# A change to a kernel

A Trainium2 kernel in raw Bass. Each change is traced through the code before it is run; then its result is given, and at the end why.

## The inputs

From the reference program:

~~~python
kernel_name = 'mk_gnn_preln_d2_gnn_r32_af7b15'
~~~

The reference program's inputs, by name, type and shape:

~~~text
x: float32 [3125, 256]
src: int32 [53125]
dst: int32 [53125]
edge_type_2: int32 [53125]
edge_weight: float32 [53125]
L0_gnn_w1: float32 [256, 256]
L0_gnn_gamma1: float32 [256]
L0_gnn_beta1: float32 [256]
L0_gnn_w2: float32 [256, 256]
L0_gnn_eps_weight: float32 [1]
L0_gnn_gamma_h: float32 [256]
L0_gnn_beta_h: float32 [256]
L1_gnn_W_rel: float32 [2, 256, 256]
L1_gnn_b_rel: float32 [2, 256]
L1_gnn_W_ih: float32 [1024, 256]
L1_gnn_b_ih: float32 [1024]
L1_gnn_b_hh: float32 [1024]
L1_gnn_W1: float32 [128, 256]
L1_gnn_b1: float32 [128]
L1_gnn_W2: float32 [128, 128]
L1_gnn_b2: float32 [128]
L1_gnn_W3: float32 [256, 128]
L1_gnn_b3: float32 [256]
~~~

## The kernel

This version passes the check below. Parts that the changes do not touch are left out, as marked.

~~~python
from contextlib import ExitStack
import numpy as np
import concourse.bass as bass
from concourse import mybir
F32 = mybir.dt.float32
BF16 = mybir.dt.bfloat16
I32 = mybir.dt.int32
ALU = mybir.AluOpType
ACT = mybir.ActivationFunctionType
AX_X = mybir.AxisListType.X
ds = bass.ds
P = 128
N = 3125
D = 256
E = 53125
CH = 13
G = 32
GP = G + 2
EG = CH * P
NPAD = G * EG - E
T = 25
TB = 5
NB = T // TB
BN = TB * P
NP = T * P
RUNS = G // 2
BLK = 196
LAST = N - (RUNS - 1) * BLK
HB = BLK // 2
LASTH = LAST - HB
WW = 408
WN = 8
AGW = WW * WN
EPS = 1e-5
assert NPAD >= 0 and RUNS * BLK >= N and AGW >= N + P and T * P >= N
assert GP * CH >= G * CH
COLS = {}
_at = 0
for _name, _n in (
    ("w1", 2 * D), ("w2", 2 * D), ("wrel", 4 * D), ("wih", 2 * 6 * P), ("m1", 2 * P), ("m2", P), ("m3", D),
    ("g1", 2), ("be1", 2), ("gh", 2), ("beh", 2), ("brel", 4), ("bih", 6), ("bhh", 6), ("b1", 1), ("b2", 1),
    ("eps", 1), ("brow", 2 * D), ("b3", D), ("ident", P), ("iota", WW), ("lim", G),
):
    COLS[_name] = (_at, _at + _n)
    _at += _n
NCOLS = _at
class Steps:
    def __init__(self, eng, sem):
        self.eng, self.sem, self.base, self.n = eng, sem, 0, 0
    def mark(self, ins):
        ins.then_inc(self.sem, 1)
        self.n += 1
    def sync(self):
        self.eng.wait_ge(self.sem, self.base + self.n)
    def enter(self, turn, per):
        self.before = self.base + self.n
        self.per = per
        self.base, self.n = turn * per + self.before, 0
    def leave(self, turns):
        assert self.n == self.per, (self.n, self.per)
        self.base, self.n = self.before + turns * self.per, 0
def wait_alone(eng, sem, value):
    eng.wait_ge(sem, value)
    eng.nop(nofuse=True)
def build(nc, x, edges, weights, firsts, params, out):
    tab = nc.dram_tensor("ln_table", (NP, D), F32, kind="Internal").ap()
    mtab = nc.dram_tensor("message_table", (2 * NP, D), F32, kind="Internal").ap()
    x1d = nc.dram_tensor("layer0_out", (NP, D), F32, kind="Internal").ap()
    with ExitStack() as ctx:
        def sb(name, shape, dt=F32):
            return ctx.enter_context(nc.sbuf_tensor(name, shape, dt))
        def sem(name):
            return ctx.enter_context(nc.semaphore(name))
        ps = ctx.enter_context(nc.psum_tensor("ps", [P, 8, 512], F32))
        par = sb("par", [P, NCOLS])
        xh = sb("xh", [P, T, D])
        h0 = sb("h0", [P, T, D])
        h0t = sb("h0t", [P, 2, NP])
        nodes = sb("nodes", [P, 2, AGW])
        deg = sb("deg", [P, AGW])
        msg = sb("msg", [P, 2 * CH, D])
        oh = sb("oh", [P, 2 * CH, P])
        ohb = sb("ohb", [P, 2 * CH, P], BF16)
        ed = sb("ed", [P, GP, 3, CH], I32)
# ... lines 85 to 87 left out
        bi = sb("bi", [P, GP], I32)
        ones = sb("ones", [P, P], BF16)
        onef = sb("onef", [P, 1])
# ... lines 91 to 98 left out
        tmp = sb("tmp", [P, G * CH])
        tmp2 = sb("tmp2", [P, G * CH])
        cnt = sb("cnt", [P, 4])
        badi = sb("badi", [1, 1], I32)
# ... lines 103 to 110 left out
        at = 0
        def view(n, parts=P):
            nonlocal at
            at += n
            return flat[0:parts, at - n:at]
        gat = view(6 * BLK).rearrange("p (k n) -> p k n", k=6)
        cc = view(6 * BLK).rearrange("p (k h n) -> p k h n", k=3, h=2)
        mm1, mm2 = view(BLK), view(BLK)
        at = 8 * BN
        xb = view(2 * D, HB).rearrange("p (a d) -> p a d", a=2)
        ost = view(2 * D, HB).rearrange("p (a d) -> p a d", a=2)
        def col(name):
            return par[:, COLS[name][0]:COLS[name][1]]
        w1 = col("w1").rearrange("p (i o) -> p i o", i=2)
        w2 = col("w2").rearrange("p (i o) -> p i o", i=2)
        wrel = col("wrel").rearrange("p (r i o) -> p r i o", r=2, i=2)
        wih = col("wih").rearrange("p (i k o) -> p i k o", i=2, k=6)
        m1 = col("m1").rearrange("p (i o) -> p i o", i=2)
        m2, m3 = col("m2"), col("m3")
        brel = col("brel").rearrange("p (r h) -> p r h", r=2)
        brow = col("brow").rearrange("p (r d) -> p r d", r=2)
        ident, iota = col("ident"), col("iota")
        s_x = [sem(f"s_xin{b}") for b in range(NB)]
        s_par, s_edge = sem("s_par"), sem("s_edge")
        s_dve, s_act = sem("s_dve"), sem("s_act")
        s_const = sem("s_const")
        s_var, s_std, s_rstd, s_h0, s_tab = (sem(n) for n in ("s_var", "s_std", "s_rstd", "s_h0", "s_tab"))
        s_tr, s_h0t = sem("s_tr"), sem("s_h0t")
        s_st = [sem(f"s_st{h}") for h in range(2)]
        s_oh = [sem(f"s_oh{h}") for h in range(2)]
# ... lines 141 to 143 left out
        s_cnt, s_cntp, s_flag = sem("s_cnt"), sem("s_cntp"), sem("s_flag")
# ... lines 145 to 150 left out
        s_y = [sem(f"s_y{k}") for k in range(2)]
# ... lines 152 to 160 left out
        def branch(eng, general, ordered):
            eng.wait_ge(s_flag, 1)
            outside = eng.value_load(badi[0:1, 0:1], min_val=0, max_val=1 << 17)
            with eng.If(outside > 0):
                general()
            with eng.Else():
                ordered()
        def windows(eng, layer, group, window=None):
            with eng.Fori(0, T) as w:
                if window:
                    window(w)
                with eng.Fori(0, G) as g:
                    group(w, g, w * G + g + layer * T * G)
        block = ctx.enter_context(nc.Block())
        @block.sync
        def _(sp):
            for b in range(NB):
                sp.dma_start(xh[:, b * TB:(b + 1) * TB, :],
                             x[b * BN:(b + 1) * BN, :].rearrange("(t p) d -> p t d", p=P)).then_inc(s_x[b], 16)
            for b in range(NB):
                sp.wait_ge(s_h0, b + 1)
                sp.dma_start(tab[b * BN:(b + 1) * BN, :].rearrange("(t p) d -> p t d", p=P),
                             h0[:, b * TB:(b + 1) * TB, :]).then_inc(s_tab, 16)
            with sp.Fori(0, NB) as b:
                sp.wait_ge(s_x1, b + 1)
                sp.dma_start(x1d[ds(b * BN, BN), :].rearrange("(t p) d -> p t d", p=P),
                             xh[:, ds(b * TB, TB), :]).then_inc(s_x1d, 16)
                sp.wait_ge(s_m, (b + 1) * TB)
                for r in range(2):
                    sp.dma_start(mtab[ds(b * BN + r * NP, BN), :].rearrange("(t p) d -> p t d", p=P),
                                 mst[:, :, r, :]).then_inc(s_mtab, 16)
            def load_rows(n):
                sp.wait_ge(ms["out"], n)
                sp.dma_start(xb[:, :, :], x1d[ds(n * BLK, BLK), :].rearrange("(a p) d -> p a d", p=HB)
                             ).then_inc(ms["xb"], 16)
            sp.wait_ge(s_x1d, 16 * NB)
            with sp.Fori(0, RUNS - 1) as n:
                load_rows(n)
                sp.wait_ge(ms["out"], n + 1)
                sp.dma_start(out[ds(n * BLK, BLK), :].rearrange("(a p) d -> p a d", p=HB),
                             ost[:, :, :]).then_inc(ms["st0"], 16)
            load_rows(RUNS - 1)
            sp.wait_ge(ms["out"], RUNS)
            at = (RUNS - 1) * BLK
            sp.dma_start(out[at:at + HB, :], ost[:, 0, :]).then_inc(ms["st1"], 16)
            sp.dma_start(out[at + HB:N, :], ost[0:LASTH, 1, :]).then_inc(ms["st1"], 16)
            sp.wait_ge(ms["st0"], 16 * (RUNS - 1))
            sp.wait_ge(ms["st1"], 32)
        @block.gpsimd
        def _(pool):
            pool.memset(ones[:, :], 1.0)
            pool.memset(onef[:, :], 1.0)
            pool.memset(epsc[:, :], EPS)
            pool.memset(nodes[:, :, :], 0.0)
            pool.memset(deg[:, :], 0.0).then_inc(s_const, 1)
            def gathers(h, turn, table, row, written):
                pool.wait_ge(*written)
                wait_alone(pool, s_st[h], turn + 1)
                for c in range(CH):
                    pool.indirect_dma_start(
                        msg[:, h * CH + c, :], None, table,
                        bass.IndirectOffsetOnAxis(ap=st[:, h, row, c:c + 1], axis=0)
                    ).then_inc(s_slot[h * CH + c], 16)
            def gather_all(layer, table, written):
                def group(w, g, t):
                    pool.wait_ge(*written)
                    wait_alone(pool, g_st, t + 1)
                    for c in range(CH):
                        pool.indirect_dma_start(
                            msg[:, c, :], None, table,
                            bass.IndirectOffsetOnAxis(ap=st[:, 0, layer, c:c + 1], axis=0)).then_inc(g_slot[c], 16)
                windows(pool, layer, group)
            def gather_runs(layer, table, written):
                with pool.Fori(0, RUNS) as i:
                    for h in range(2):
                        gathers(h, i + (RUNS + 1 - h) * layer, table, layer, written)
            for layer, table, written in ((0, tab, (s_tab, 16 * NB)), (1, mtab, (s_mtab, 32 * NB))):
                branch(pool, lambda: gather_all(layer, table, written), lambda: gather_runs(layer, table, written))
        @block.tensor
        def _(pe):
            pe.wait_ge(s_par, 16)
            for t in range(T):
                if t % TB == 0:
                    pe.wait_ge(s_h0, t // TB + 1)
                if t >= 2:
                    pe.wait_ge(s_h0t, t - 1)
                for h in range(2):
                    last = pe.transpose(ps[:, 3 + t % 2, h * P:(h + 1) * P], h0[:, t, h * P:(h + 1) * P], ident)
                last.then_inc(s_tr, 1)
            pe.wait_ge(s_const, 1)
            def products(h, turn, layer, chunks):
                if chunks[0] == 0:
                    pe.wait_ge(s_oh[h], turn + (1 - h) * layer + 1)
                    pe.wait_ge(s_add[h], turn)
                last = chunk_products(h, layer, chunks, s_slot, turn * 16 + 16)
                if chunks[-1] == CH - 1:
                    last.then_inc(s_sum[h], 1)
# ... lines 258 to 269 left out
            def sum_all(layer):
                def group(w, g, t):
                    pe.wait_ge(g_oh, t + 1)
                    pe.wait_ge(g_add, t)
                    chunk_products(0, layer, range(CH), g_slot, t * 16 + 16).then_inc(g_sum, 1)
                windows(pe, layer, group)
            def z_mm(n, w):
                pe.wait_ge(zs["yb"], n + 1)
                pe.wait_ge(zs["cp"], n)
                for o in range(2):
                    for i in range(2):
                        last = pe.matmul(ps[:, 2, o * BLK:o * BLK + w], w1[:, i, o * P:(o + 1) * P], yb[:, i, 0:w],
                                         start=(i == 0), stop=(i == 1), skip_group_check=True)
                last.then_inc(zs["mm"], 1)
            early, late = list(range(6)), list(range(6, CH))
            def edge_loop(layer, dense):
                o = layer * RUNS
                full = early + late
                products(0, o, layer, full)
                products(1, o, layer, full)
                products(0, 1 + o, layer, full)
                with pe.Fori(1, RUNS - 1) as i:
                    dense(i - 1, BLK, lambda part: products(1, i + o, layer, part), i + o + 1, None)
                    products(0, i + o + 1, layer, full)
                dense(RUNS - 2, BLK, lambda part: products(1, RUNS - 1 + o, layer, part), RUNS + o, None)
                dense(RUNS - 1, LAST, None, RUNS + o, RUNS + o)
            def dense0(n, w, more, added_a, added_b):
                if more:
                    more(early)
                z_mm(n, w)
                if more:
                    more(late)
            def count_outside():
                pe.wait_ge(s_cnt, 1)
                pe.matmul(ps[0:1, 5, 0:1], cnt[:, 2:3], onef[:, :], start=True, stop=True).then_inc(s_cntp, 1)
            count_outside()
            def general0():
                sum_all(0)
                with pe.Fori(0, RUNS - 1) as n:
                    z_mm(n, BLK)
                z_mm(RUNS - 1, LAST)
            branch(pe, general0, lambda: edge_loop(0, dense0))
            def w2_mm(n, turn, k, w):
                pe.wait_ge(s_hr, n + 1)
                pe.wait_ge(s_y[k], turn)
                for o in range(2):
                    for i in range(2):
                        last = pe.matmul(ps[:, 6 + k, o * BLK:o * BLK + w], w2[:, i, o * P:(o + 1) * P],
                                         nodes[:, i, ds(n * BLK, w)], start=(i == 0), stop=(i == 1),
                                         skip_group_check=True)
                last.then_inc(s_w2[k], 1)
# ... lines 321 to 325 left out
            def to_nodes(b):
                pe.wait_ge(s_r, b + 1)
                pe.wait_ge(s_h1t, b)
                for t in range(TB):
                    for h in range(2):
                        last = pe.transpose(ps[:, 3 + t // 2, (t % 2) * D + h * P:(t % 2) * D + (h + 1) * P],
                                            r_sb[:, h, t * P:(t + 1) * P], ident)
                last.then_inc(s_ta, 1)
            def to_features(b):
                pe.wait_ge(s_h1, b + 1)
                pe.wait_ge(s_x1, b + 1)
                for t in range(TB):
                    for h in range(2):
                        last = pe.transpose(ps[:, 3 + t // 2, (t % 2) * D + h * P:(t % 2) * D + (h + 1) * P],
                                            h1[:, t, h * P:(h + 1) * P], ident)
                last.then_inc(s_tb, 1)
            def first_mm(b):
                pe.wait_ge(s_h1t, b + 1)
                k = 0
                for r in range(2):
                    for o in range(2):
                        for c in range(2):
                            pe.wait_ge(s_hid, b * 8 + (k - 1 if k >= 2 else 0))
                            for i in range(2):
                                last = pe.matmul(ps[:, 6 + k % 2, 0:BN // 2], wrel[:, r, i, o * P:(o + 1) * P],
# ... lines 351 to 354 left out
            def second_mm(b, tiles):
                pe.wait_ge(s_hid, b * 8 + 8)
                for t in tiles:
                    pe.wait_ge(s_l2a, b * TB + (t - 1 if t >= 2 else 0))
                    for r in range(2):
                        for i in range(2):
                            last = pe.matmul(ps[:, t % 2, r * D:(r + 1) * D], hid[:, r, i, t * P:(t + 1) * P],
                                             wrel[:, r, i, :], start=(i == 0), stop=(i == 1), skip_group_check=True)
                    last.then_inc(s_l2, 1)
# ... lines 364 to 373 left out
            def dense1(n, w, more, added_a, added_b):
# ... lines 375 to 397 left out
                pe.matmul(ps[:, 2, BLK:BLK + w], m2, mm1[:, 0:w], start=True, stop=True,
                          skip_group_check=True).then_inc(ms["w2"], 1)
                if more:
                    more([9, 10, 11, 12])
# ... lines 402 to 404 left out
                pe.matmul(ps[0:w - HB, 6, D:2 * D], mm2[:, HB:w], m3, start=True, stop=True,
                          skip_group_check=True).then_inc(ms["w3"], 1)
            def general1():
                sum_all(1)
                pe.wait_ge(g_add, 2 * T * G)
                with pe.Fori(0, RUNS - 1) as n:
                    dense1(n, BLK, None, None, None)
                dense1(RUNS - 1, LAST, None, None, None)
            branch(pe, general1, lambda: edge_loop(1, dense1))
        @block.scalar
        def _(act):
            act.dma_start(ed[:, :, :, :], edges).then_inc(s_edge, 16)
            act.dma_start(bi[:, :], firsts).then_inc(s_edge, 16)
            act.dma_start(ew[:, :, :], weights).then_inc(s_edge, 16)
            act.dma_start(par[:, :], params).then_inc(s_par, 16)
            act.wait_ge(s_const, 1)
            def spread(b, k, var, done, count):
                act.wait_ge(var, count)
                act.activation(lm[:, k, 3, :], lm[:, k, 2, :], ACT.Sqrt, bias=epsc[:, 0:1]).then_inc(done, 1)
            def normal0(b):
                act.wait_ge(s_rstd, b + 1)
                for t in range(TB):
                    last = act.activation(h0[:, b * TB + t, :], xh[:, b * TB + t, :], ACT.Relu,
                                          bias=lm[:, b, 5, t:t + 1], scale=lm[:, b, 4, t:t + 1])
                last.then_inc(s_h0, 1)
            spread(0, 0, s_var, s_std, 1)
            for b in range(NB):
                if b + 1 < NB:
                    spread(b + 1, b + 1, s_var, s_std, b + 2)
                normal0(b)
            act.wait_ge(s_par, 16)
            for t in range(T):
                act.wait_ge(s_tr, t + 1)
                act.activation(h0t[:, :, t * P:(t + 1) * P],
                               ps[:, 3 + t % 2, 0:2 * P].rearrange("p (h n) -> p h n", h=2), ACT.Copy,
                               scale=col("eps")[:, 0:1]).then_inc(s_h0t, 1)
            def z_act(n, w):
                act.wait_ge(zs["degm"], n + 1)
                act.activation(deg[:, ds(n * BLK, w)], deg[:, ds(n * BLK, w)], ACT.Sqrt).then_inc(zs["degs"], 1)
                act.wait_ge(zs["mm"], n + 1)
                act.activation(nodes[:, :, ds(n * BLK, w)],
                               ps[:, 2, 0:2 * BLK].rearrange("p (h n) -> p h n", h=2)[:, :, 0:w],
                               ACT.Copy).then_inc(zs["cp"], 1)
            with act.Fori(0, RUNS - 1) as n:
                z_act(n, BLK)
            z_act(RUNS - 1, LAST)
            def bn_std(k):
                act.wait_ge(s_bnv[k], 1)
                act.activation(bns[:, k, 0, :], bnv[:, k, :, 1], ACT.Sqrt, bias=epsc[:, 0:1]).then_inc(s_bnd[k], 1)
            bn_std(0)
            act.wait_ge(s_bn[0], 1)
            def relu_z(n, w):
                for h in range(2):
                    last = act.activation(nodes[:, h, ds(n * BLK, w)], nodes[:, h, ds(n * BLK, w)], ACT.Relu,
                                          bias=bns[:, 0, 3, h:h + 1], scale=bns[:, 0, 2, h:h + 1])
                last.then_inc(s_hr, 1)
            with act.Fori(0, RUNS - 1) as n:
                relu_z(n, BLK)
            relu_z(RUNS - 1, LAST)
            bn_std(1)
            act.wait_ge(s_bn[1], 1)
            def relu_y(b):
                act.wait_ge(s_ta, b)
                for h in range(2):
                    last = act.activation(r_sb[:, h, :], nodes[:, h, ds(b * BN, BN)], ACT.Relu,
                                          bias=bns[:, 1, 3, h:h + 1], scale=bns[:, 1, 2, h:h + 1])
                last.then_inc(s_r, 1)
            def normal1(b, tiles):
                if tiles[0] == 0:
                    act.wait_ge(s_rstd1, b + 1)
                    act.wait_ge(s_tb, b)
                for t in tiles:
                    last = act.activation(h1[:, t, :], xh[:, ds(b * TB + t, 1), :].rearrange("p a d -> p (a d)"),
                                          ACT.Relu, bias=lm[:, 0, 5, t:t + 1], scale=lm[:, 0, 4, t:t + 1])
                if tiles[-1] == TB - 1:
                    last.then_inc(s_h1, 1)
            def hidden(b, ks):
                for k in ks:
                    r, o, c = k // 4, k // 2 % 2, k % 2
                    act.wait_ge(s_l1, b * 8 + k + 1)
                    act.activation(hid[:, r, o, c * (BN // 2):(c + 1) * (BN // 2)], ps[:, 6 + k % 2, 0:BN // 2],
                                   ACT.Relu, bias=brel[:, r, o:o + 1]).then_inc(s_hid, 1)
            def message_relu(b):
                for t in range(TB):
                    act.wait_ge(s_l2a, b * TB + t + 1)
                    act.activation(mst[:, t, :, :], mst[:, t, :, :], ACT.Relu).then_inc(s_m, 1)
            relu_y(0)
            spread(0, 0, s_var1, s_std1, 1)
            normal1(0, list(range(TB)))
            with act.Fori(0, NB - 1) as b:
                relu_y(b + 1)
                hidden(b, [0, 1, 2, 3, 4, 5])
                spread(b + 1, 0, s_var1, s_std1, b + 2)
                hidden(b, [6])
                normal1(b + 1, [0, 1, 2])
                hidden(b, [7])
                normal1(b + 1, [3, 4])
                message_relu(b)
            hidden(NB - 1, list(range(8)))
            message_relu(NB - 1)
            def mlp_act(n, w):
                act.wait_ge(ms["gmm"], n + 1)
                for k in range(6):
                    last = act.activation(gat[:, k, 0:w], ps[:, 3 + k // 2, (k % 2) * BLK:(k % 2) * BLK + w],
                                          ACT.Tanh if k in (2, 3) else ACT.Sigmoid, bias=bg[:, k:k + 1])
                last.then_inc(ms["gact"], 1)
                act.wait_ge(ms["c"], n + 1)
                act.activation(cc[:, 1, :, 0:w], cc[:, 0, :, 0:w], ACT.Tanh).then_inc(ms["tc"], 1)
                act.wait_ge(ms["w1"], n + 1)
                act.activation(mm1[:, 0:w], ps[:, 2, 0:w], ACT.Relu, bias=col("b1")).then_inc(ms["a1"], 1)
                act.wait_ge(ms["w2"], n + 1)
                act.activation(mm2[:, 0:w], ps[:, 2, BLK:BLK + w], ACT.Relu, bias=col("b2")).then_inc(ms["a2"], 1)
            with act.Fori(0, RUNS - 1) as n:
                mlp_act(n, BLK)
            mlp_act(RUNS - 1, LAST)
        @block.vector
        def _(dve):
            own = Steps(dve, s_dve)
            dve.wait_ge(s_edge, 48)
            dve.scalar_tensor_tensor(out=ed[:, :, 1, :], in0=ed[:, :, 1, :], scalar=float(NP), in1=ed[:, :, 0, :],
                                     op0=ALU.mult, op1=ALU.add)
            own.mark(dve.tensor_tensor(ed[:, :, 2, :].bitcast(F32), ed[:, :, 2, :],
                                       bi[:, :].rearrange("p (g o) -> p g o", o=1).broadcast_to([P, GP, CH]),
                                       ALU.subtract))
            dve.wait_ge(s_const, 1)
            def row_moments(k, var):
                me, mo, ve, vo = lst[:, :, 1], lst[:, :, 4], lst[:, :, 2], lst[:, :, 5]
                own.sync()
                dve.tensor_tensor(lm[:, k, 0, :], me, mo, ALU.add)
                dve.tensor_tensor(lm[:, k, 1, :], me, mo, ALU.subtract)
                own.mark(dve.tensor_tensor(lm[:, k, 2, :], ve, vo, ALU.add))
                own.sync()
                dve.tensor_scalar(lm[:, k, 0, :], lm[:, k, 0, :], 0.5, None, ALU.mult)
                own.mark(dve.scalar_tensor_tensor(out=lm[:, k, 1, :], in0=lm[:, k, 1, :], scalar=D / 4.0,
                                                  in1=lm[:, k, 1, :], op0=ALU.mult, op1=ALU.mult))
                own.sync()
                own.mark(dve.tensor_tensor(lm[:, k, 2, :], lm[:, k, 2, :], lm[:, k, 1, :], ALU.add))
                own.sync()
                dve.tensor_scalar(lm[:, k, 2, :], lm[:, k, 2, :], 1.0 / D, None, ALU.mult).then_inc(var, 1)
            def row_scales(k, std, count, done):
                dve.wait_ge(std, count)
                own.mark(dve.reciprocal(lm[:, k, 4, :], lm[:, k, 3, :]))
                own.sync()
                dve.scalar_tensor_tensor(out=lm[:, k, 5, :], in0=lm[:, k, 0, :], scalar=-1.0, in1=lm[:, k, 4, :],
                                         op0=ALU.mult, op1=ALU.mult).then_inc(done, 1)
            for b in range(NB):
                dve.wait_ge(s_x[b], 16)
                for t in range(TB):
                    last = dve.bn_stats(lst[:, t, :], xh[:, b * TB + t, :])
                own.mark(last)
                row_moments(b, s_var)
                if b >= 1:
                    row_scales(b - 1, s_std, b, s_rstd)
            row_scales(NB - 1, s_std, NB, s_rstd)
            def stage(h, turn, g, layer):
                if layer == 0:
                    dve.tensor_copy(stw[:, h, :], ew[:, ds(g, 1), :].rearrange("p a c -> p (a c)"))
                dve.tensor_copy(st[:, h, :, :], ed[:, ds(g, 1), :, :].rearrange("p a k c -> p (a k) c")
                                ).then_inc(s_st[h], 1)
                dve.wait_ge(s_st[h], turn + (1 - h) * layer + 1)
                one_hots(h, layer).then_inc(s_oh[h], 1)
            def one_hots(h, layer):
                rel = st[:, h, 2, :].bitcast(F32)
                for c in range(CH):
                    k = h * CH + c
                    if layer == 0:
                        dve.tensor_scalar(oh[:, k, :], iota[:, 0:P], rel[:, c:c + 1], stw[:, h, c:c + 1],
                                          ALU.is_equal, ALU.mult)
                        last = dve.tensor_scalar(ohb[:, k, :], iota[:, 0:P], rel[:, c:c + 1], None, ALU.is_equal)
                    else:
                        last = dve.tensor_scalar(oh[:, k, :], iota[:, 0:P], rel[:, c:c + 1], None, ALU.is_equal)
                return last
            def add(h, turn, g, layer):
                dve.wait_ge(s_sum[h], turn + 1)
                base = dve.value_load(bi[0:1, ds(g, 1)], min_val=0, max_val=N - 1)
                dve.wait_ge(s_add[1 - h], turn + h)
                if layer == 0:
                    dve.tensor_tensor(deg[:, ds(base, P)], deg[:, ds(base, P)], ps[:, h, 2 * P:3 * P], ALU.add)
                win = nodes[:, :, ds(base, P)]
                dve.tensor_tensor(win, win, ps[:, h, 0:2 * P].rearrange("p (h n) -> p h n", h=2), ALU.add
                                  ).then_inc(s_add[h], 1)
            def z_in(n, w, general=False):
                dve.wait_ge(zs["mm"], n)
                if general:
                    dve.wait_ge(g_add, T * G)
                elif w == BLK:
                    dve.wait_ge(s_add[0], n + 2)
                else:
                    dve.wait_ge(s_add[1], RUNS)
                dve.tensor_tensor(yb[:, :, 0:w], nodes[:, :, ds(n * BLK, w)], h0t[:, :, ds(n * BLK, w)],
                                  ALU.add).then_inc(zs["yb"], 1)
                d = deg[:, ds(n * BLK, w)]
                dve.tensor_scalar(d, d, 1.0, None, ALU.max).then_inc(zs["degm"], 1)
            def z_out(n, w, general=False):
                wait_alone(dve, zs["degs"], n + 1)
                d = deg[:, ds(n * BLK, w)]
                dve.reciprocal(d, d)
                wait_alone(dve, zs["cp"], n + 1)
                for h in range(2):
                    last = dve.bn_stats(zst[:, h, ds(n, 1), :].rearrange("p a s -> p (a s)"),
                                        nodes[:, h, ds(n * BLK, w)])
                last.then_inc(zs["st"], 1)
            def edge_loop(layer, before, after, per):
                o = layer * RUNS
                stage(0, o, 0, layer)
                stage(1, o, 1, layer)
                add(0, o, 0, layer)
                stage(0, 1 + o, 2, layer)
                add(1, o, 1, layer)
                stage(1, 1 + o, 3, layer)
                add(0, 1 + o, 2, layer)
                stage(0, 2 + o, 4, layer)
                with dve.Fori(1, RUNS - 1) as i:
                    own.enter(i - 1, per)
                    before(i - 1, BLK)
                    add(1, i + o, i * 2 + 1, layer)
                    stage(1, i + o + 1, i * 2 + 3, layer)
                    after(i - 1, BLK)
                    add(0, i + o + 1, i * 2 + 2, layer)
                    stage(0, i + o + 2, i * 2 + 4, layer)
                    own.leave(RUNS - 2)
                before(RUNS - 2, BLK)
                add(1, RUNS - 1 + o, G - 1, layer)
                after(RUNS - 2, BLK)
                before(RUNS - 1, LAST)
                after(RUNS - 1, LAST)
            def general(layer, before, after):
                at_branch = own.base, own.n
                dve.memset(woff[:, :], -float(P)).then_inc(g_off, 1)
                def window(w):
                    dve.wait_ge(g_off, w + layer * (T + 1) + 1)
                    dve.tensor_scalar(woff[:, :], woff[:, :], float(P), None, ALU.add).then_inc(g_off, 1)
                    wait_alone(dve, g_off, w + layer * (T + 1) + 2)
                def group(w, g, t):
                    dve.tensor_copy(stw[:, 0, :], ew[:, ds(g, 1), :].rearrange("p a c -> p (a c)"))
                    dve.scalar_tensor_tensor(
                        out=st[:, 0, 2, :].bitcast(F32),
                        in0=ed[:, ds(g, 1), 2, :].rearrange("p a c -> p (a c)").bitcast(F32), scalar=woff[:, 0:1],
                        in1=bi[:, ds(g, 1)].broadcast_to([P, CH]), op0=ALU.subtract, op1=ALU.add)
                    dve.tensor_copy(st[:, 0, 0:2, :], ed[:, ds(g, 1), 0:2, :].rearrange("p a k c -> p (a k) c")
                                    ).then_inc(g_st, 1)
                    dve.wait_ge(g_st, t + 1)
                    one_hots(0, layer).then_inc(g_oh, 1)
                    dve.wait_ge(g_sum, t + 1)
                    if layer == 0:
                        d = deg[:, ds(w * P, P)]
                        dve.tensor_tensor(d, d, ps[:, 0, 2 * P:3 * P], ALU.add)
                    win = nodes[:, :, ds(w * P, P)]
                    dve.tensor_tensor(win, win, ps[:, 0, 0:2 * P].rearrange("p (h n) -> p h n", h=2), ALU.add
                                      ).then_inc(g_add, 1)
                    wait_alone(dve, g_add, t + 1)
                windows(dve, layer, group, window)
                with dve.Fori(0, RUNS - 1) as n:
                    own.enter(n, layer)
                    before(n, BLK, True)
                    after(n, BLK, True)
                    own.leave(RUNS - 1)
                before(RUNS - 1, LAST, True)
                after(RUNS - 1, LAST, True)
                own.base, own.n = at_branch
            def outside():
                rel = ed[:, 0:G, 2, :].bitcast(F32)
                t1 = tmp[:, :].rearrange("p (g c) -> p g c", g=G)
                t2 = tmp2[:, :].rearrange("p (g c) -> p g c", g=G)
                own.mark(dve.tensor_scalar(t1, rel, 0.0, None, ALU.is_lt))
                own.sync()
                own.mark(dve.scalar_tensor_tensor(out=t2, in0=rel, scalar=float(P - 1), in1=t1, op0=ALU.is_gt,
                                                  op1=ALU.add))
                own.sync()
                dve.reduce_sum(cnt[:, 0:1], tmp2[:, :], axis=AX_X)
                own.mark(dve.tensor_tensor(tmp[:, 0:G], bi[:, 0:G], col("lim"), ALU.is_lt))
                own.sync()
                own.mark(dve.reduce_sum(cnt[:, 1:2], tmp[:, 0:G], axis=AX_X))
                own.sync()
                dve.tensor_tensor(cnt[:, 2:3], cnt[:, 0:1], cnt[:, 1:2], ALU.add).then_inc(s_cnt, 1)
                dve.wait_ge(s_cntp, 1)
                dve.tensor_scalar(badi[:, :], ps[0:1, 5, 0:1], -float(NPAD), None, ALU.add).then_inc(s_flag, 1)
                for b in range(NB):
                    sl = slice(b * TB, (b + 1) * TB)
                    last = dve.tensor_tensor(xh[:, sl, :], xh[:, sl, :], h0[:, sl, :], ALU.add)
                own.mark(last)
                own.mark(dve.tensor_tensor(bg[:, :], col("bih"), col("bhh"), ALU.add))
            dve.wait_ge(s_par, 16)
            outside()
            own.sync()
            branch(dve, lambda: general(0, z_in, z_out), lambda: edge_loop(0, z_in, z_out, 0))
            dve.wait_ge(zs["st"], RUNS)
            def bn_scales(k, stats, gamma, beta):
                own.sync()
                for h in range(2):
                    last = dve.bn_aggr(bnv[:, k, h, :], stats[:, h, :, :].rearrange("p r s -> p (r s)"))
                last.then_inc(s_bnv[k], 1)
                dve.wait_ge(s_bnd[k], 1)
                own.mark(dve.reciprocal(bns[:, k, 1, :], bns[:, k, 0, :]))
                own.sync()
                own.mark(dve.tensor_tensor(bns[:, k, 2, :], bns[:, k, 1, :], gamma, ALU.mult))
                own.sync()
                own.mark(dve.tensor_tensor(bns[:, k, 1, :], bnv[:, k, :, 0], bns[:, k, 2, :], ALU.mult))
                own.sync()
                dve.tensor_tensor(bns[:, k, 3, :], beta, bns[:, k, 1, :], ALU.subtract).then_inc(s_bn[k], 1)
            bn_scales(0, zst, col("g1"), col("be1"))
            def y_out(n, turn, k, w):
                dve.wait_ge(s_w2[k], turn + 1)
                y = nodes[:, :, ds(n * BLK, w)]
                d = deg[:, ds(n * BLK, w)]
                last = None
                for h in range(2):
                    last = dve.tensor_tensor(nodes[:, h, ds(n * BLK, w)], ps[:, 6 + k, h * BLK:h * BLK + w], d,
                                             ALU.mult)
                last.then_inc(s_y[k], 1)
                wait_alone(dve, s_y[k], turn + 1)
                for h in range(2):
                    last = dve.bn_stats(yst[:, h, ds(n, 1), :].rearrange("p a s -> p (a s)"),
                                        nodes[:, h, ds(n * BLK, w)])
                own.mark(last)
            with dve.Fori(0, RUNS // 2 - 1) as j:
                own.enter(j, 2)
                for k in range(2):
# ... lines 723 to 742 left out
            def features(b):
                dve.wait_ge(s_tb, b + 1)
                for t, k, bank in banks:
                    last = dve.tensor_copy(
                        h1t[:, :, t * P:(t + k) * P].rearrange("p h (t n) -> p t h n", t=k),
                        ps[:, bank, 0:k * D].rearrange("p (t h n) -> p t h n", t=k, h=2))
                last.then_inc(s_h1t, 1)
            def message_bias(b, tiles):
                if tiles[0] == 0:
                    dve.wait_ge(s_mtab, b * 32)
                for t in tiles:
                    dve.wait_ge(s_l2, b * TB + t + 1)
                    dve.tensor_tensor(mst[:, t, :, :], ps[:, t % 2, :].rearrange("p (r d) -> p r d", r=2), brow,
                                      ALU.add).then_inc(s_l2a, 1)
            residual(0)
            features(0)
            with dve.Fori(0, NB - 1) as b:
# ... lines 760 to 764 left out
                own.leave(NB - 1)
            dve.wait_ge(s_r, NB)
            own.mark(dve.memset(nodes[:, :, :], 0.0))
            message_bias(NB - 1, list(range(TB)))
            def mlp_in(n, w, general=False):
                dve.wait_ge(ms["gact"], n + 1)
                dve.tensor_tensor(cc[:, 0, :, 0:w], gat[:, 0:2, 0:w], gat[:, 2:4, 0:w], ALU.mult
                                  ).then_inc(ms["c"], 1)
                dve.wait_ge(ms["tc"], n + 1)
                dve.tensor_tensor(cc[:, 2, :, 0:w], gat[:, 4:6, 0:w], cc[:, 1, :, 0:w], ALU.mult
                                  ).then_inc(ms["hn"], 1)
            def mlp_out(n, w, general=False):
                dve.wait_ge(ms["w3"], n + 1)
                dve.wait_ge(ms["xb"], n * 16 + 16)
# ... lines 779 to 788 left out
def kernel(**inputs):
# ... lines 790 to 792 left out
    def chunks(a, fill):
        full = np.full(GP * EG, fill, a.dtype)
        full[:E] = a
        return full.reshape(GP, CH, P).transpose(2, 0, 1)
    edges = np.stack([chunks(g["src"], 0), chunks(g["edge_type_2"], 0), chunks(g["dst"], -1)], axis=2)
    firsts = np.zeros(GP, np.int32)
    firsts[:G] = g["dst"][::EG]
    def halves(w):
        return np.ascontiguousarray(w.T).reshape(-1, P, w.shape[0]).transpose(1, 0, 2).reshape(P, -1)
    def cols(v):
        return v.reshape(-1, P).T
    used = [0, 1, 4, 5, 6, 7]
    wih = g["L1_gnn_W_ih"].reshape(8, P, D)[used].reshape(6 * P, D)
    pieces = {
# ... lines 807 to 810 left out
        "gh": cols(g["L0_gnn_gamma_h"]), "beh": cols(g["L0_gnn_beta_h"]), "brel": cols(g["L1_gnn_b_rel"]),
        "bih": cols(g["L1_gnn_b_ih"])[:, used], "bhh": cols(g["L1_gnn_b_hh"])[:, used],
        "b1": cols(g["L1_gnn_b1"]), "b2": cols(g["L1_gnn_b2"]),
        "eps": np.broadcast_to(g["L0_gnn_eps_weight"][None], (P, 1)),
        "brow": np.broadcast_to(g["L1_gnn_b_rel"].reshape(1, -1), (P, 2 * D)),
        "b3": np.broadcast_to(g["L1_gnn_b3"][None], (P, D)),
        "ident": np.eye(P, dtype=np.float32),
        "iota": np.broadcast_to(np.arange(WW, dtype=np.float32), (P, WW)),
        "lim": np.broadcast_to(np.array([max(k - 1, 0) // 2 * BLK for k in range(G)], np.float32), (P, G)),
    }
    params = np.zeros((P, NCOLS), np.float32)
    for name, (a, b) in COLS.items():
        params[:, a:b] = pieces[name]
    x = np.zeros((NP, D), np.float32)
    x[:N] = g["x"]
    arrays = {
        "x": x,
        "edges": np.ascontiguousarray(edges.astype(np.int32)),
        "weights": np.ascontiguousarray(chunks(g["edge_weight"], 0)),
        "firsts": np.ascontiguousarray(np.broadcast_to(firsts, (P, GP))),
        "params": params,
    }
    nc = _bacc.Bacc("TRN2", target_bir_lowering=False, num_devices=1)
    args = [nc.dram_tensor("in_" + n, a.shape, mybir.dt.from_np(a.dtype), kind="ExternalInput").ap()
            for n, a in arrays.items()]
    out = nc.dram_tensor("out", (N, D), F32, kind="ExternalOutput").ap()
    build(nc, *args, out)
    r = _run(nc, [{"in_" + n: a for n, a in arrays.items()}], core_ids=[0])
    return r.results[0]["out"]
~~~

## The check

Each version is built for the chip and then run in the instruction-level simulator with its race detector on. The run must end, and the outputs must be finite and agree with the reference within bounds. A version can fail by a data race, a semaphore race, a deadlock, NaN or inf, wrong values, a read of memory that it has not written, or a refusal by the build. The simulator fills memory that was never written with NaN and refuses most reads of bytes that still belong to an earlier tile. The race detector takes semaphore waits and drains, with what follows from them, as order. Queue order serves between TensorE's matmuls and transposes, except in the row-tile case below; on another engine it does not order a compute instruction's write after an earlier compute instruction's read, whatever the distance. It also counts as data races, when nothing orders them, two engines on one PSUM bank and 32-partition quadrant, reads included; two matmuls from different row tiles of one tiling mode into one bank and quadrant; and two Pool instructions in which different Q7 cores both read or both write the same 16 partitions, the cores being counted from each operand's start partition. A wait on an engine's compute instruction covers its earlier compute instructions. Most reads of SBUF or PSUM bytes last written under another tensor's name are refused, padding included.

## Change 1, to the kernel above

~~~diff
--- before.py
+++ after.py
@@ -28,22 +28,23 @@
 LAST = N - (RUNS - 1) * BLK
 HB = BLK // 2
 LASTH = LAST - HB
-WW = 408
-WN = 8
-AGW = WW * WN
+AGW = N + P + 11
 EPS = 1e-5
 assert NPAD >= 0 and RUNS * BLK >= N and AGW >= N + P and T * P >= N
 assert GP * CH >= G * CH
-COLS = {}
-_at = 0
-for _name, _n in (
+EARLY = (("eps", 1), ("ident", P), ("iota", P), ("lim", G), ("bih", 6), ("bhh", 6))
+LATE = (
     ("w1", 2 * D), ("w2", 2 * D), ("wrel", 4 * D), ("wih", 2 * 6 * P), ("m1", 2 * P), ("m2", P), ("m3", D),
-    ("g1", 2), ("be1", 2), ("gh", 2), ("beh", 2), ("brel", 4), ("bih", 6), ("bhh", 6), ("b1", 1), ("b2", 1),
-    ("eps", 1), ("brow", 2 * D), ("b3", D), ("ident", P), ("iota", WW), ("lim", G),
-):
-    COLS[_name] = (_at, _at + _n)
-    _at += _n
-NCOLS = _at
+    ("g1", 2), ("be1", 2), ("gh", 2), ("beh", 2), ("brel", 4), ("b1", 1), ("b2", 1), ("brow", 2 * D), ("b3", D),
+)
+def columns(names):
+    out, at = {}, 0
+    for name, n in names:
+        out[name] = (at, at + n)
+        at += n
+    return out, at
+EARLY_COLS, NEARLY = columns(EARLY)
+LATE_COLS, NLATE = columns(LATE)
 class Steps:
     def __init__(self, eng, sem):
         self.eng, self.sem, self.base, self.n = eng, sem, 0, 0
@@ -62,7 +63,7 @@
 def wait_alone(eng, sem, value):
     eng.wait_ge(sem, value)
     eng.nop(nofuse=True)
-def build(nc, x, edges, weights, firsts, params, out):
+def build(nc, x, edges, weights, firsts, early, late, out):
     tab = nc.dram_tensor("ln_table", (NP, D), F32, kind="Internal").ap()
     mtab = nc.dram_tensor("message_table", (2 * NP, D), F32, kind="Internal").ap()
     x1d = nc.dram_tensor("layer0_out", (NP, D), F32, kind="Internal").ap()
@@ -72,7 +73,8 @@
         def sem(name):
             return ctx.enter_context(nc.semaphore(name))
         ps = ctx.enter_context(nc.psum_tensor("ps", [P, 8, 512], F32))
-        par = sb("par", [P, NCOLS])
+        early_sb = sb("early_sb", [P, NEARLY])
+        late_sb = sb("late_sb", [P, NLATE])
         xh = sb("xh", [P, T, D])
         h0 = sb("h0", [P, T, D])
         h0t = sb("h0t", [P, 2, NP])
@@ -120,7 +122,9 @@
         xb = view(2 * D, HB).rearrange("p (a d) -> p a d", a=2)
         ost = view(2 * D, HB).rearrange("p (a d) -> p a d", a=2)
         def col(name):
-            return par[:, COLS[name][0]:COLS[name][1]]
+            if name in EARLY_COLS:
+                return early_sb[:, slice(*EARLY_COLS[name])]
+            return late_sb[:, slice(*LATE_COLS[name])]
         w1 = col("w1").rearrange("p (i o) -> p i o", i=2)
         w2 = col("w2").rearrange("p (i o) -> p i o", i=2)
         wrel = col("wrel").rearrange("p (r i o) -> p r i o", r=2, i=2)
@@ -130,8 +134,8 @@
         brel = col("brel").rearrange("p (r h) -> p r h", r=2)
         brow = col("brow").rearrange("p (r d) -> p r d", r=2)
         ident, iota = col("ident"), col("iota")
-        s_x = [sem(f"s_xin{b}") for b in range(NB)]
-        s_par, s_edge = sem("s_par"), sem("s_edge")
+        s_xin = [sem(f"s_xin{b}") for b in range(NB)]
+        s_par, s_late, s_edge = sem("s_par"), sem("s_late"), sem("s_edge")
         s_dve, s_act = sem("s_dve"), sem("s_act")
         s_const = sem("s_const")
         s_var, s_std, s_rstd, s_h0, s_tab = (sem(n) for n in ("s_var", "s_std", "s_rstd", "s_h0", "s_tab"))
@@ -176,7 +180,9 @@
         def _(sp):
             for b in range(NB):
                 sp.dma_start(xh[:, b * TB:(b + 1) * TB, :],
-                             x[b * BN:(b + 1) * BN, :].rearrange("(t p) d -> p t d", p=P)).then_inc(s_x[b], 16)
+                             x[b * BN:(b + 1) * BN, :].rearrange("(t p) d -> p t d", p=P)).then_inc(s_xin[b], 16)
+            sp.wait_ge(s_xin[NB - 1], 16)
+            sp.dma_start(late_sb[:, :], late).then_inc(s_late, 16)
             for b in range(NB):
                 sp.wait_ge(s_h0, b + 1)
                 sp.dma_start(tab[b * BN:(b + 1) * BN, :].rearrange("(t p) d -> p t d", p=P),
@@ -211,7 +217,6 @@
             pool.memset(ones[:, :], 1.0)
             pool.memset(onef[:, :], 1.0)
             pool.memset(epsc[:, :], EPS)
-            pool.memset(nodes[:, :, :], 0.0)
             pool.memset(deg[:, :], 0.0).then_inc(s_const, 1)
             def gathers(h, turn, table, row, written):
                 pool.wait_ge(*written)
@@ -238,6 +243,9 @@
                 branch(pool, lambda: gather_all(layer, table, written), lambda: gather_runs(layer, table, written))
         @block.tensor
         def _(pe):
+            pe.wait_ge(s_const, 1)
+            pe.wait_ge(s_cnt, 1)
+            pe.matmul(ps[0:1, 5, 0:1], cnt[:, 2:3], onef[:, :], start=True, stop=True).then_inc(s_cntp, 1)
             pe.wait_ge(s_par, 16)
             for t in range(T):
                 if t % TB == 0:
@@ -247,7 +255,7 @@
                 for h in range(2):
                     last = pe.transpose(ps[:, 3 + t % 2, h * P:(h + 1) * P], h0[:, t, h * P:(h + 1) * P], ident)
                 last.then_inc(s_tr, 1)
-            pe.wait_ge(s_const, 1)
+            pe.wait_ge(s_late, 16)
             def products(h, turn, layer, chunks):
                 if chunks[0] == 0:
                     pe.wait_ge(s_oh[h], turn + (1 - h) * layer + 1)
@@ -299,10 +307,6 @@
                 z_mm(n, w)
                 if more:
                     more(late)
-            def count_outside():
-                pe.wait_ge(s_cnt, 1)
-                pe.matmul(ps[0:1, 5, 0:1], cnt[:, 2:3], onef[:, :], start=True, stop=True).then_inc(s_cntp, 1)
-            count_outside()
             def general0():
                 sum_all(0)
                 with pe.Fori(0, RUNS - 1) as n:
@@ -416,7 +420,7 @@
             act.dma_start(ed[:, :, :, :], edges).then_inc(s_edge, 16)
             act.dma_start(bi[:, :], firsts).then_inc(s_edge, 16)
             act.dma_start(ew[:, :, :], weights).then_inc(s_edge, 16)
-            act.dma_start(par[:, :], params).then_inc(s_par, 16)
+            act.dma_start(early_sb[:, :], early).then_inc(s_par, 16)
             act.wait_ge(s_const, 1)
             def spread(b, k, var, done, count):
                 act.wait_ge(var, count)
@@ -451,6 +455,7 @@
             def bn_std(k):
                 act.wait_ge(s_bnv[k], 1)
                 act.activation(bns[:, k, 0, :], bnv[:, k, :, 1], ACT.Sqrt, bias=epsc[:, 0:1]).then_inc(s_bnd[k], 1)
+            act.wait_ge(s_late, 16)
             bn_std(0)
             act.wait_ge(s_bn[0], 1)
             def relu_z(n, w):
@@ -491,15 +496,20 @@
             relu_y(0)
             spread(0, 0, s_var1, s_std1, 1)
             normal1(0, list(range(TB)))
-            with act.Fori(0, NB - 1) as b:
-                relu_y(b + 1)
+            relu_y(1)
+            def message_turn(b, ahead):
                 hidden(b, [0, 1, 2, 3, 4, 5])
                 spread(b + 1, 0, s_var1, s_std1, b + 2)
                 hidden(b, [6])
                 normal1(b + 1, [0, 1, 2])
                 hidden(b, [7])
                 normal1(b + 1, [3, 4])
+                if ahead:
+                    relu_y(b + 2)
                 message_relu(b)
+            with act.Fori(0, NB - 2) as b:
+                message_turn(b, True)
+            message_turn(NB - 2, False)
             hidden(NB - 1, list(range(8)))
             message_relu(NB - 1)
             def mlp_act(n, w):
@@ -520,13 +530,29 @@
         @block.vector
         def _(dve):
             own = Steps(dve, s_dve)
+            dve.memset(nodes[:, :, :], 0.0)
             dve.wait_ge(s_edge, 48)
             dve.scalar_tensor_tensor(out=ed[:, :, 1, :], in0=ed[:, :, 1, :], scalar=float(NP), in1=ed[:, :, 0, :],
                                      op0=ALU.mult, op1=ALU.add)
             own.mark(dve.tensor_tensor(ed[:, :, 2, :].bitcast(F32), ed[:, :, 2, :],
                                        bi[:, :].rearrange("p (g o) -> p g o", o=1).broadcast_to([P, GP, CH]),
                                        ALU.subtract))
-            dve.wait_ge(s_const, 1)
+            rel = ed[:, 0:G, 2, :].bitcast(F32)
+            dve.wait_ge(s_par, 16)
+            own.sync()
+            t1 = tmp[:, :].rearrange("p (g c) -> p g c", g=G)
+            t2 = tmp2[:, :].rearrange("p (g c) -> p g c", g=G)
+            own.mark(dve.tensor_scalar(t1, rel, 0.0, None, ALU.is_lt))
+            own.sync()
+            own.mark(dve.scalar_tensor_tensor(out=t2, in0=rel, scalar=float(P - 1), in1=t1, op0=ALU.is_gt,
+                                              op1=ALU.add))
+            own.sync()
+            dve.reduce_sum(cnt[:, 0:1], tmp2[:, :], axis=AX_X)
+            own.mark(dve.tensor_tensor(tmp[:, 0:G], bi[:, 0:G], col("lim"), ALU.is_lt))
+            own.sync()
+            own.mark(dve.reduce_sum(cnt[:, 1:2], tmp[:, 0:G], axis=AX_X))
+            own.sync()
+            dve.tensor_tensor(cnt[:, 2:3], cnt[:, 0:1], cnt[:, 1:2], ALU.add).then_inc(s_cnt, 1)
             def row_moments(k, var):
                 me, mo, ve, vo = lst[:, :, 1], lst[:, :, 4], lst[:, :, 2], lst[:, :, 5]
                 own.sync()
@@ -548,13 +574,16 @@
                 dve.scalar_tensor_tensor(out=lm[:, k, 5, :], in0=lm[:, k, 0, :], scalar=-1.0, in1=lm[:, k, 4, :],
                                          op0=ALU.mult, op1=ALU.mult).then_inc(done, 1)
             for b in range(NB):
-                dve.wait_ge(s_x[b], 16)
+                dve.wait_ge(s_xin[b], 16)
                 for t in range(TB):
                     last = dve.bn_stats(lst[:, t, :], xh[:, b * TB + t, :])
                 own.mark(last)
                 row_moments(b, s_var)
                 if b >= 1:
                     row_scales(b - 1, s_std, b, s_rstd)
+                else:
+                    dve.wait_ge(s_cntp, 1)
+                    dve.tensor_scalar(badi[:, :], ps[0:1, 5, 0:1], -float(NPAD), None, ALU.add).then_inc(s_flag, 1)
             row_scales(NB - 1, s_std, NB, s_rstd)
             def stage(h, turn, g, layer):
                 if layer == 0:
@@ -608,6 +637,10 @@
                 o = layer * RUNS
                 stage(0, o, 0, layer)
                 stage(1, o, 1, layer)
+                if layer == 0:
+                    residual_and_biases()
+                else:
+                    dve.wait_ge(s_late, 16)
                 add(0, o, 0, layer)
                 stage(0, 1 + o, 2, layer)
                 add(1, o, 1, layer)
@@ -630,6 +663,8 @@
                 after(RUNS - 1, LAST)
             def general(layer, before, after):
                 at_branch = own.base, own.n
+                if layer == 0:
+                    residual_and_biases()
                 dve.memset(woff[:, :], -float(P)).then_inc(g_off, 1)
                 def window(w):
                     dve.wait_ge(g_off, w + layer * (T + 1) + 1)
@@ -662,33 +697,15 @@
                 before(RUNS - 1, LAST, True)
                 after(RUNS - 1, LAST, True)
                 own.base, own.n = at_branch
-            def outside():
-                rel = ed[:, 0:G, 2, :].bitcast(F32)
-                t1 = tmp[:, :].rearrange("p (g c) -> p g c", g=G)
-                t2 = tmp2[:, :].rearrange("p (g c) -> p g c", g=G)
-                own.mark(dve.tensor_scalar(t1, rel, 0.0, None, ALU.is_lt))
-                own.sync()
-                own.mark(dve.scalar_tensor_tensor(out=t2, in0=rel, scalar=float(P - 1), in1=t1, op0=ALU.is_gt,
-                                                  op1=ALU.add))
-                own.sync()
-                dve.reduce_sum(cnt[:, 0:1], tmp2[:, :], axis=AX_X)
-                own.mark(dve.tensor_tensor(tmp[:, 0:G], bi[:, 0:G], col("lim"), ALU.is_lt))
-                own.sync()
-                own.mark(dve.reduce_sum(cnt[:, 1:2], tmp[:, 0:G], axis=AX_X))
-                own.sync()
-                dve.tensor_tensor(cnt[:, 2:3], cnt[:, 0:1], cnt[:, 1:2], ALU.add).then_inc(s_cnt, 1)
-                dve.wait_ge(s_cntp, 1)
-                dve.tensor_scalar(badi[:, :], ps[0:1, 5, 0:1], -float(NPAD), None, ALU.add).then_inc(s_flag, 1)
+            def residual_and_biases():
                 for b in range(NB):
                     sl = slice(b * TB, (b + 1) * TB)
                     last = dve.tensor_tensor(xh[:, sl, :], xh[:, sl, :], h0[:, sl, :], ALU.add)
                 own.mark(last)
                 own.mark(dve.tensor_tensor(bg[:, :], col("bih"), col("bhh"), ALU.add))
-            dve.wait_ge(s_par, 16)
-            outside()
-            own.sync()
             branch(dve, lambda: general(0, z_in, z_out), lambda: edge_loop(0, z_in, z_out, 0))
             dve.wait_ge(zs["st"], RUNS)
+            dve.wait_ge(s_late, 16)
             def bn_scales(k, stats, gamma, beta):
                 own.sync()
                 for h in range(2):
@@ -707,11 +724,9 @@
                 dve.wait_ge(s_w2[k], turn + 1)
                 y = nodes[:, :, ds(n * BLK, w)]
                 d = deg[:, ds(n * BLK, w)]
-                last = None
-                for h in range(2):
-                    last = dve.tensor_tensor(nodes[:, h, ds(n * BLK, w)], ps[:, 6 + k, h * BLK:h * BLK + w], d,
-                                             ALU.mult)
-                last.then_inc(s_y[k], 1)
+                both = ps[:, 6 + k, 0:2 * BLK].rearrange("p (h n) -> p h n", h=2)[:, :, 0:w]
+                d2 = d.rearrange("p (o n) -> p o n", o=1).broadcast_to([P, 2, w])
+                dve.tensor_tensor(y, both, d2, ALU.mult).then_inc(s_y[k], 1)
                 wait_alone(dve, s_y[k], turn + 1)
                 for h in range(2):
                     last = dve.bn_stats(yst[:, h, ds(n, 1), :].rearrange("p a s -> p (a s)"),
@@ -815,12 +830,14 @@
         "brow": np.broadcast_to(g["L1_gnn_b_rel"].reshape(1, -1), (P, 2 * D)),
         "b3": np.broadcast_to(g["L1_gnn_b3"][None], (P, D)),
         "ident": np.eye(P, dtype=np.float32),
-        "iota": np.broadcast_to(np.arange(WW, dtype=np.float32), (P, WW)),
+        "iota": np.broadcast_to(np.arange(P, dtype=np.float32), (P, P)),
         "lim": np.broadcast_to(np.array([max(k - 1, 0) // 2 * BLK for k in range(G)], np.float32), (P, G)),
     }
-    params = np.zeros((P, NCOLS), np.float32)
-    for name, (a, b) in COLS.items():
-        params[:, a:b] = pieces[name]
+    def packed(cols, n):
+        a = np.zeros((P, n), np.float32)
+        for name, (i, j) in cols.items():
+            a[:, i:j] = pieces[name]
+        return a
     x = np.zeros((NP, D), np.float32)
     x[:N] = g["x"]
     arrays = {
@@ -828,7 +845,8 @@
         "edges": np.ascontiguousarray(edges.astype(np.int32)),
         "weights": np.ascontiguousarray(chunks(g["edge_weight"], 0)),
         "firsts": np.ascontiguousarray(np.broadcast_to(firsts, (P, GP))),
-        "params": params,
+        "early": packed(EARLY_COLS, NEARLY),
+        "late": packed(LATE_COLS, NLATE),
     }
     nc = _bacc.Bacc("TRN2", target_bir_lowering=False, num_devices=1)
     args = [nc.dram_tensor("in_" + n, a.shape, mybir.dt.from_np(a.dtype), kind="ExternalInput").ap()
~~~

### Trace

1. Hunks in order.
 - `AGW = N + P + 11`. The parameter columns are split into `EARLY` and `LATE`, and `iota` narrows from 408 to 128.
 - `build` takes `early` and `late`. The buffer `par` becomes `early_sb` and `late_sb`, and `col` picks between them.
 - `s_x` is renamed `s_xin`, and `s_late` is new.
 - SP loads `late_sb` after `s_xin[4]`.
 - Pool drops its memset of `nodes`. DVE gains it as its first instruction.
 - The PE count matmul (bank 5, `s_cntp`) moves ahead of the transposes, and a wait on `s_late` follows them.
 - ACT loads `early_sb`, waits on `s_late` before `bn_std(0)`, and issues `relu_y` one batch ahead.
 - DVE drops its `s_const` wait and counts outside edges before the layer norm. It writes `badi` after batch 0.
 - `xh += h0` and `bg` move into `residual_and_biases`, called inside the two arms of the branch.
 - `y_out` becomes one multiply over `nodes`, bank 6+k and `deg`.
 - Host packing follows the column split.

2. Sizes. `AGW` is 3125 + 128 + 11 = 3264, and 408 * 8 is also 3264, so `nodes` and `deg` keep their shape. `iota` is read in `one_hots` as `iota[:, 0:P]`, which is exactly its new width. The parameter buffers together shrink by 280 columns, so no space question arises.

3. Who writes each parameter before its first read? `ident`, `eps`, `iota`, `lim`, `bih` and `bhh` are in `early_sb`. PE and ACT wait `s_par` 16 before the transposes and the `eps` scale, and DVE waits it before `col("lim")`. The weights are in `late_sb`: PE waits `s_late` before `products`, ACT before `bn_std(0)`, and DVE before `bn_scales(0, ...)`. Each reading engine has its own wait, so these reads are covered.

4. Can the new start deadlock? PE waits `s_const` (Pool memsets only) and `s_cnt` 1. DVE reaches the `s_cnt` increment after `s_edge` 48 and `s_par` 16, both from ACT DMAs issued before any ACT wait. DVE then does batch 0 and waits `s_cntp` 1, given by PE's matmul, which no longer waits for transposes. SP's wait on `s_xin[4]` depends only on DMAs already issued. No cycle forms.

5. The DVE memset of `nodes` carries no increment. Its first reader is `add`, on DVE. Later marks such as `own.mark(last)` with `own.sync()` follow it, and a wait on an engine's compute instruction covers its earlier compute instructions. `deg` is memset by Pool and DVE no longer waits `s_const`, but the first `add` waits `s_sum[0]`, which PE gives after its own `s_const` wait. Both are ordered.

6. Does `tmp` race with itself in the moved count? The `is_gt` op that reads `t1` is marked and synced before `tmp[:, 0:G]` is rewritten. The final add into `cnt[:, 2:3]` follows a sync covering both sums. Bank 5 is written by the count matmul, then read after `s_cntp`; the transposes that may overlap use banks 3 and 4. No conflict here.

7. The moved residual needs its producers. It reads `h0[:, sl, :]` and overwrites `xh[:, sl, :]` for all five batches. ACT's `normal0(b)` reads `xh` and writes `h0`, and its last activation gives `s_h0`. So what tells DVE that `normal0` has finished?

8. Before the change, `outside()` waited `s_cntp` 1 and then did `xh += h0`. PE issued that count matmul after the loop of 25 transposes, at whose t = 20 PE waited `s_h0` 5. Thus `s_cntp` 1 implied that all five `normal0` calls were complete. That wait carried the order for `h0` and `xh`.

9. After the change, the count matmul precedes every `s_h0` wait, so `s_cntp` says nothing of `h0`. List the DVE waits up to the residual. In the layer norm loop it waits `s_xin[b]`, its own `s_dve`, `s_cntp` and `s_std`. The last is `row_scales(NB - 1, s_std, NB, s_rstd)`, waiting `s_std` 5. Then `branch` waits `s_flag` 1, which DVE itself increments. `stage(0, 0, 0, 0)` waits `s_st[0]` 1 and `stage(1, 0, 1, 0)` waits `s_st[1]` 1, both incremented by DVE. Then comes `residual_and_biases()`. The first wait on PE, `s_sum[0]` 1, is in `add`, after it.

10. Does `s_std` 5 cover the ACT work? ACT issues spread(0), spread(1), normal0(0), spread(2), normal0(1), spread(3), normal0(2), spread(4), normal0(3), normal0(4). The fifth `s_std` increment is spread(4), so it covers normal0(0) to normal0(2). normal0(3) and normal0(4) come after it. normal0(4) even waits `s_rstd` 5, which DVE gives in the same `row_scales` call.

11. For b = 3 and 4, tiles 15 to 24, DVE therefore reads `h0` with no wait behind ACT's write, and writes `xh` with no wait behind ACT's read. The two `stage` calls put 78 one-hot operations in between (52 + 26 over two halves would overcount; see next step), but elapsed time is not a semaphore.

12. Correction of the count: at layer 0 each half has 13 chunks with two operations each, 26 per stage and 52 for both. The point stands: those operations only make the finite values likely to be right. The Trainium skill's architecture overview says engines run in parallel and synchronize only through semaphores, and none links these two.

13. The other arm, `general(0, ...)`, calls the residual first, with even less in between, so it lacks the order too. The own counts agree across arms: `at_branch` is restored and the ordered arm adds the same two marks.

14. Remaining places. `relu_y(b + 2)` waits `s_ta` b+2, and ACT has already passed `s_var1` b+2 for batch b+1. The deciding body of `residual` is left out, so how that ties to `s_ta` is not guessed. In `y_out`, one PSUM input of shape [P, 2, w] and a broadcast SBUF input give [P, 2, w] output, and only one tensor input is in PSUM, as the skill's PSUM page requires. `s_y[k]` still follows the whole read.

15. Weighing: the one fault found is the lost order between ACT's `normal0(3)` and `normal0(4)` and DVE's `xh += h0`. It exists on every schedule, since no wait chain joins them. The values may well come out right in simulated time, but the race detector would be expected to report `h0` or `xh` before the run finishes. The forecast is a data race.

Verdict before the run: it fails with a data race (chance of passing: 4 in 100).

### Result

The version failed with a data race.

~~~text
RaceCondition: Single-core race (core 0)
READ(h0) without proper synchronization with prior op WRITE(h0) which is Activation instruction #25, but this READ is only synchronized with Activation instructions through #24.
Prior Instruction I-1820 : ACT Activation wait:S[s_rstd]>=4 out=[dt.float32@h0_set+3840:[[6400, 128], [1, 256]]] in=[dt.float32@xh_set+3840:[[6400, 128], [1, 256]], dt.float32@lm_set+115:[[150, 128], [1, 1]], dt.float32@lm_set+110:[[150, 128], [1, 1]], 0] func=ActivationFunctionType.Relu 
Current Instruction I-2537 : DVE TensorTensor out=[dt.float32@xh_set+3840:[[6400, 128], [1, 1280]]] in=[dt.float32@xh_set+3840:[[6400, 128], [1, 1280]], dt.float32@h0_set+3840:[[6400, 128], [1, 1280]]] op=AluOpType.add 
~~~

## Trying a fix

Step 11 found it. Activation #25 is tile 15 of `normal0(3)` (offset 3840 = 15 * 256, `s_rstd` at 4); the #24 reached is `spread(4)`, counting four DMAs. I-2537 is the b = 3 residual add. Both arms need `s_h0` at 5, hence the shared helper.

~~~diff
--- before.py
+++ after.py
@@ -699,4 +699,5 @@
                 own.base, own.n = at_branch
             def residual_and_biases():
+                dve.wait_ge(s_h0, NB)
                 for b in range(NB):
                     sl = slice(b * TB, (b + 1) * TB)
~~~

`s_h0` at 5 comes from the last activation of `normal0(4)`, so every write of `h0` by `normal0` and read of `xh` precedes the adds in both arms. ACT needs only `s_rstd` 5, which DVE gives before the branch, so no cycle forms, and the own counts stay. What remains is a fault the race hid, perhaps in the earlier `relu_y` or the broadcast multiply; the printed orders there look sound. Chance of passing: 90 in 100.

The patched version passed the check.

The run confirms that the wait ends the race in the arm of the branch that it takes; that it serves the other arm too follows from the code, since both call the helper. The patched version was not run on a chip. It cures the fault. The adds for b = 0 to 2 give up their overlap with `normal0(4)`; a wait on `s_h0` b + 1 inside the loop would keep it. In the forecast, "read of `xh`" holds only for `normal0`, since `normal1` reads it later. "ACT needs only `s_rstd` 5" omits `s_var` and `s_const`, also given in time.

## Why change 1 failed

The rule is the check's: a read after another engine's write, and a write after its read, need an order that follows from semaphore waits or drains. Before the change, `s_cntp` 1 supplied it, since PE had waited `s_h0` 5 before the count matmul. The Trainium skill's architecture page agrees that engines synchronize only through semaphores and that unsynced access is a real hazard, so a chip is exposed. Whether timing would hide it there is not run.

The trace in hindsight. The forecast was right, by the right cause. Steps 8 to 10 decided it: the lost `s_h0` order through `s_cntp`, and `s_std` 5 reaching only as far as spread(4).

Step 8 is false in "the loop of 25 transposes": it has 25 trips of two, so 50 transposes. Step 9 is false in "The first wait on PE": `s_cntp` 1, which the same step lists, is an earlier wait on PE, and `s_sum[0]` 1 is the next one. Step 11 is false in "78 one-hot operations"; two stages of 26 give 52, as step 12 corrects.

The result names `h0` for batch 3; the `normal0(4)` pair and the `xh` write after read follow from the code but are not named by the message. The pass of the patched version settles that the other moves, among them the `y_out` multiply and the early `relu_y`, raise no complaint in the check. Step 14 left `residual`, whose body is left out, open.

To carry over. When a matmul or other handshake is moved earlier, list every order its semaphore gave by way of the waits its engine had passed before it, here `s_h0` 5 carried by `s_cntp`, and check that each later user of those bytes is still ordered behind that work, by this or another chain of waits.
